# A change to a kernel

A Trainium2 kernel in Tile for eight cores. Each change is traced through the code before it is run; then its result is given, and at the end why.

## The inputs

From the reference program:

~~~python
kernel_name = 'mk_conv_preact_d1_conv_nchw256_r4_c3fd2f'
_drawn_inputs = setup_float32
def setup_float32(seed: int=0):
    np.random.seed(seed)
    _w = jnp.asarray
    def _rec_inputs():
        import jax
        import jax.numpy as jnp
        _gk = jax.random.key(0)
        x = -0.0001732 + 1 * jax.random.normal(jax.random.fold_in(_gk, 1), (8, 64, 48, 48), jnp.float32)
        return x
    x = _rec_inputs()
    def _L0_conv_setup():
        import jax, jax.numpy as jnp
        import numpy as np
        B, IN_C, OUT_C, K, S, H, W = (8, 64, 64, 3, 8, 48, 48)
        key = jax.random.key(0)
        k1, k2, k3, k4, k5 = jax.random.split(key, 5)
        fan_in = IN_C * K * K
        return {'x': jax.random.normal(k1, (B, IN_C, H, W), jnp.float32), 'coupler_w': jax.random.normal(k2, (S, IN_C, 1, 1), jnp.float32) * 0.05, 'coupler_b': jax.random.normal(k3, (S,), jnp.float32) * 0.05, 'weight': jax.random.normal(k4, (OUT_C, IN_C, S, K, K), jnp.float32) * (1.0 / np.sqrt(fan_in)), 'bias': jax.random.normal(k5, (OUT_C,), jnp.float32) * 0.05}
    _L0_conv_all = _L0_conv_setup()
    _L0_conv_in = {k: v for k, v in _L0_conv_all.items() if k in ('coupler_w', 'coupler_b', 'weight', 'bias')}
    del _L0_conv_all
    return {'x': x, 'L0_conv_coupler_w': _L0_conv_in['coupler_w'], 'L0_conv_coupler_b': _L0_conv_in['coupler_b'], 'L0_conv_weight': _L0_conv_in['weight'], 'L0_conv_bias': _L0_conv_in['bias']}
def setup_float32(seed=0):
    import zlib
    import numpy as np
    out = dict(_drawn_inputs(seed))
    spreads = {}
    factors = {'L0_conv_coupler_b': 3.982}
    for name, (base, spread) in spreads.items():
        noise = np.random.default_rng([zlib.crc32(name.encode()), seed]).standard_normal(out[name].shape)
        drawn = base * np.exp(spread * noise) if base else spread * noise
        out[name] = jnp.asarray(drawn.astype(out[name].dtype))
    for name, factor in factors.items():
        out[name] = (out[name] * factor).astype(out[name].dtype)
    return out
def setup_inputs():
    return {k: jnp.asarray(v).astype(jnp.bfloat16) for k, v in setup_float32(0).items()}
~~~

## The kernel

This version passes the check below.

~~~python
import numpy as np
import ml_dtypes
import concourse.bass as bass
import concourse.tile as tile
from concourse import mybir
from concourse.libnrt import PhysicalAddress, get_fabric, logical_to_physical_core_id
AX = ("core_a", "core_b", "hbm")
F32 = mybir.dt.float32
BF16 = mybir.dt.bfloat16
ALU = mybir.AluOpType
ACTF = mybir.ActivationFunctionType
AXX = mybir.AxisListType.X
POOL, SP, PE, ACT, DVE = (
    mybir.EngineType.Pool,
    mybir.EngineType.SP,
    mybir.EngineType.PE,
    mybir.EngineType.Activation,
    mybir.EngineType.DVE,
)
W = 48
HALF = 1152
PAIRS = [(1, 10), (2, 11), (0, 9), (3, 12), (4, 13), (5, 14), (6, 15), (7, 8), (16, 17)]
NP = 2 * len(PAIRS)
CHUNKS = [(0, 3, 2), (3, 2, 2), (5, 2, 2), (7, 2, 1), (16, 2, 1)]
def input_shard_spec():
    return {"x": (AX, None, None, None)}
def _mask(src_logical, dst_logical):
    s = PhysicalAddress.from_phys(logical_to_physical_core_id(src_logical))
    d = PhysicalAddress.from_phys(logical_to_physical_core_id(dst_logical))
    return d, get_fabric().get_dma_mask(s.rid, int(s.se_id), d.rid, int(d.se_id))
def kernel(tc: tile.TileContext, ins: dict, outs: list) -> None:
    nc = tc.nc
    x, cw, cb = ins["x"], ins["L0_conv_coupler_w"], ins["L0_conv_coupler_b"]
    wgt, bias = ins["L0_conv_weight"], ins["L0_conv_bias"]
    out = outs[0]
    p = np.arange(128)
    gm = ((p[:, None] % 64) // 2 == (p[None, :] % 64) // 2).astype(np.float32) * 0.25
    eye = np.zeros((128, 192), np.float32)
    eye[p, 64 + p % 64] = 1.0
    gm_d = nc.inline_tensor(gm, name="group_mean")
    eye_d = nc.inline_tensor(eye.astype(ml_dtypes.bfloat16), name="eyes")
    with (
        tc.sbuf_pool(name="const", bufs=1) as cp,
        tc.tile_pool(name="work", bufs=3) as wp,
        tc.tile_pool(name="cv", bufs=3, space=bass.MemoryType.PSUM) as cvp,
        tc.tile_pool(name="tp", bufs=1, space=bass.MemoryType.PSUM) as tpp,
    ):
        xr = cp.tile([128, 2, HALF], BF16, name="xr")
        wraw = cp.tile([128, 32, 8, 9], BF16, name="wraw")
        gmt = cp.tile([128, 128], F32, name="gmt")
        eyes = cp.tile([128, 192], BF16, name="eyes_sb")
        eye8 = cp.tile([8, 8], BF16, name="eye8")
        cw8 = cp.tile([8, 2, 64], BF16, name="cw8")
        bst = cp.tile([128, 1], BF16, name="bst")
        cbr = cp.tile([1, 8], BF16, name="cbr")
        cb9 = cp.tile([1, 9, 8], BF16, name="cb9")
        ones = cp.tile([1, 128], BF16, name="ones")
        zz = cp.tile([128, 512], BF16, name="zz")
        cwt = cp.tile([128, 8], BF16, name="cwt")
        bsf = cp.tile([128, 1], F32, name="bsf")
        epst = cp.tile([128, 1], F32, name="epst")
        xk = [cp.tile([128, 2, 26, W], BF16, name=f"xk{k}") for k in range(3)]
        res = [cp.tile([64 * h, n * 128], BF16, name=f"res{i}") for i, (_, n, h) in enumerate(CHUNKS)]
        land = [cp.tile([64 * h, 7, n * 128], BF16, name=f"land{i}") for i, (_, n, h) in enumerate(CHUNKS)]
        of = out.rearrange("b c h w -> c b (h w)")
        def psum():
            return cvp.tile([128, 2, 512], F32, name="cv")
        xf = x[0].rearrange("c h w -> c (h w)")
        xh = x[0].rearrange("c (h r) w -> h c (r w)", h=2)
        X1 = 640
        def load_w(eng, e, o):
            eng.dma_start(
                out=wraw[e * 64 : e * 64 + 64, o : o + 16],
                in_=wgt[e * 32 + o : e * 32 + o + 16].rearrange("o i s a b -> i o s (a b)"),
            )
        with tc.manual_schedule(engines={PE, ACT, DVE, SP}):
            nc.vector.memset(zz[:], 0.0)
            nc.vector.memset(epst[:], 1e-5)
            nc.scalar.preload_act_table_set("natural_log_exp_and_others")
            nc.sync.dma_start(out=xr[:, 0, 0:X1], in_=xh[:, :, 0:X1])
            nc.sync.dma_start(out=xr[:, 0, X1:HALF], in_=xh[:, :, X1:HALF])
            nc.scalar.dma_start(out=gmt[:], in_=gm_d[:, :])
            for o in (0, 16):
                load_w(nc.sync, 0, o)
                load_w(nc.scalar, 1, o)
            for e in range(2):
                nc.sync.dma_start(
                    out=xr[e * 64 : e * 64 + 64, 1, :], in_=xf[:, (1 - e) * HALF : (1 - e) * HALF + HALF]
                )
            nc.sync.dma_start(out=eyes[:], in_=eye_d[:, :])
            for e in range(2):
                nc.sync.dma_start(out=bst[e * 64 : e * 64 + 64, :], in_=bias[:].unsqueeze(1))
            nc.gpsimd.dma_start(out=cw8[:], in_=cw.rearrange("s c a b -> s (a b) c").broadcast_to([8, 2, 64]))
            nc.gpsimd.dma_start(out=cbr[:], in_=cb[:].unsqueeze(0))
            nc.gpsimd.memset(eye8[:], 0.0)
            nc.gpsimd.affine_select(
                out=eye8[:],
                in_=eye8[:],
                pattern=[[1, 8]],
                compare_op=ALU.not_equal,
                fill=1.0,
                base=0,
                channel_multiplier=-1,
            )
            nc.gpsimd.memset(ones[:], 1.0)
            nc.gpsimd.memset(xk[0][:, :, :, 0:1], 0.0)
            nc.gpsimd.memset(xk[2][:, :, :, 47:48], 0.0)
            for k in range(3):
                nc.gpsimd.memset(xk[k][0:64, 0, 0, :], 0.0)
                nc.gpsimd.memset(xk[k][0:64, 1, 25, :], 0.0)
                nc.gpsimd.memset(xk[k][64:128, 1, 0, :], 0.0)
                nc.gpsimd.memset(xk[k][64:128, 0, 25, :], 0.0)
            nc.gpsimd.tensor_copy(cb9[:], cbr[:].unsqueeze(1).broadcast_to([1, 9, 8]))
            nc.gpsimd.tensor_copy(bsf[:], bst[:])
            warm = tpp.tile([128, 2, 512], F32, name="warm", tag="tp")
            def spin(n, lhs):
                for _ in range(n):
                    nc.tensor.matmul(warm[:, 0, :], lhs, zz[:], start=True, stop=True)
            spin(9, zz[:, 0:128])
            st = cp.tile([128, 4, 6], F32, name="st")
            for i, (c0, c1) in enumerate(((0, 320), (320, 640), (640, 896), (896, 1152))):
                nc.vector.bn_stats(st[:, i, :], xr[:, 0, c0:c1])
            mv = cp.tile([128, 3], F32, name="mv")
            mvb = cp.tile([128, 1], BF16, name="mvb")
            nc.vector.bn_aggr(mv[:, 0:2], st[:])
            nc.vector.tensor_tensor(mv[:, 2:3], mv[:, 0:1], mv[:, 0:1], op=ALU.mult)
            nc.vector.tensor_copy(mvb[:], mv[:, 0:1])
            sml = psum()
            gp = psum()
            nc.tensor.matmul(
                sml[:, 0, 0:8], cw8[:].rearrange("s d c -> s (d c)"), eye8[:], start=True, stop=True
            )
            nc.tensor.matmul(gp[:, 0, 0:3], gmt[:], mv[:], start=True, stop=True)
            spin(7, mvb[:].broadcast_to([128, 128]))
            nc.vector.tensor_copy(cwt[:], sml[:, 0, 0:8])
            gs = cp.tile([128, 3], F32, name="gs")
            nv = cp.tile([128, 1], F32, name="nv")
            m2e = cp.tile([128, 1], F32, name="m2e")
            lv = cp.tile([128, 1], F32, name="lv")
            rs = cp.tile([128, 1], F32, name="rs")
            nb = cp.tile([128, 1], F32, name="nb")
            nc.vector.tensor_copy(gs[:], gp[:, 0, 0:3])
            nc.vector.scalar_tensor_tensor(
                nv[:], gs[:, 0:1], gs[:, 0:1], gs[:, 1:2], op0=ALU.mult, op1=ALU.subtract
            )
            nc.vector.tensor_tensor(m2e[:], gs[:, 2:3], epst[:], op=ALU.add)
            nc.scalar.activation(lv[:], nv[:], ACTF.Ln, scale=-1.0, bias=m2e[:])
            nc.scalar.activation(rs[:], lv[:], ACTF.Exp, scale=-0.5)
            nc.vector.scalar_tensor_tensor(
                nb[:], gs[:, 0:1], -1.0, rs[:], op0=ALU.mult, op1=ALU.mult
            )
            xr4 = xr[:].rearrange("p b (r w) -> p b r w", w=W)
            def norm(k, b, r0, r1):
                if k == 1:
                    o, i = xk[1][:, b, 1 + r0 : 1 + r1, :], xr4[:, b, r0:r1, :]
                elif k == 0:
                    o, i = xk[0][:, b, 1 + r0 : 1 + r1, 1:48], xr4[:, b, r0:r1, 0:47]
                else:
                    o, i = xk[2][:, b, 1 + r0 : 1 + r1, 0:47], xr4[:, b, r0:r1, 1:48]
                if k == 0:
                    nc.scalar.activation(o, i, ACTF.Identity, scale=rs[:], bias=nb[:])
                else:
                    nc.vector.tensor_scalar(o, i, gs[:, 0:1], rs[:], op0=ALU.subtract, op1=ALU.mult)
            norm(0, 0, 0, 8)
            norm(0, 0, 8, 24)
            norm(1, 0, 0, 24)
            norm(2, 0, 0, 24)
            xflat = [t[:].rearrange("p b r w -> p b (r w)") for t in xk]
            lg = tpp.tile([128, 2, 512], F32, name="lg", tag="tp")
            for h in range(2):
                nc.tensor.matmul(
                    lg[:, h, 0:72], ones[:], cb9[:].rearrange("p g s -> p (g s)"), start=True, stop=False
                )
            for g in range(9):
                for e in range(2):
                    nc.tensor.matmul(
                        lg[:, e, g * 8 : g * 8 + 8],
                        xflat[1][e * 64 : e * 64 + 64, 0, 48 + g * 128 : 48 + g * 128 + 128],
                        cwt[e * 64 : e * 64 + 64, :],
                        start=False,
                        stop=g == 8,
                    )
            B4 = [128, 2, 9, 8]
            l2 = cp.tile(B4, F32, name="l2")
            ee = cp.tile(B4, F32, name="ee")
            s1 = cp.tile(B4, F32, name="s1")
            sel = cp.tile([128, 18, 8], F32, name="sel")
            mx = cp.tile([128, 2, 9], F32, name="mx")
            sm = cp.tile([128, 2, 9], F32, name="sm")
            sm2 = cp.tile([128, 2, 9], F32, name="sm2")
            rc = cp.tile([128, 2, 9], F32, name="rc")
            r2 = cp.tile([128, 2, 9], F32, name="r2")
            sel4 = sel[:].rearrange("p (h g) s -> p h g s", h=2)
            lgv = lg[:, :, 0:72].rearrange("p h (g s) -> p h g s", s=8)
            nc.vector.tensor_reduce(mx[:], lgv, axis=AXX, op=ALU.max)
            nc.vector.tensor_tensor(l2[:], lgv, mx[:].unsqueeze(3).broadcast_to(B4), op=ALU.subtract)
            nc.scalar.activation(ee[:], l2[:], ACTF.Exp)
            norm(1, 1, 0, 24)
            norm(2, 1, 0, 24)
            norm(0, 1, 0, 10)
            norm(0, 1, 10, 24)
            nc.vector.tensor_reduce(sm[:], ee[:], axis=AXX, op=ALU.add)
            nc.vector.reciprocal(rc[:], sm[:])
            nc.vector.tensor_tensor(sm2[:], sm[:], rc[:], op=ALU.mult)
            nc.vector.tensor_tensor(s1[:], ee[:], rc[:].unsqueeze(3).broadcast_to(B4), op=ALU.mult)
            nc.vector.reciprocal(r2[:], sm2[:])
            nc.vector.tensor_tensor(sel4, s1[:], r2[:].unsqueeze(3).broadcast_to(B4), op=ALU.mult)
            for k in (1, 2, 0):
                nc.gpsimd.tensor_copy(xk[k][64:128, 0, 0, :], xk[k][64:128, 1, 24, :])
                nc.gpsimd.tensor_copy(xk[k][64:128, 1, 25, :], xk[k][64:128, 0, 1, :])
                nc.gpsimd.tensor_copy(xk[k][0:64, 1, 0, :], xk[k][0:64, 0, 24, :])
                nc.gpsimd.tensor_copy(xk[k][0:64, 0, 25, :], xk[k][0:64, 1, 1, :])
            def conv_pass(n):
                pair, q = PAIRS[n // 2], n % 2
                cv = psum()
                for i, tap in enumerate((1, 4, 7, 2, 5, 8, 0, 3, 6)):
                    kh, kw = divmod(tap, 3)
                    for e in range(2):
                        b, g = divmod(pair[e ^ q], 9)
                        off = g * 128 + kh * W
                        nc.tensor.matmul(
                            cv[:, e ^ q, 0:256],
                            xflat[kw][e * 64 : e * 64 + 64, b ^ e, off : off + 128],
                            wraw[e * 64 : e * 64 + 64, :, :, tap].rearrange("p o s -> p s o"),
                            start=i == 0,
                            stop=i == 8,
                        )
                return cv
            prod, t1, t2, t3 = {}, {}, {}, {}
            def mul(n, cv):
                i, q = divmod(n, 2)
                ta, tb = PAIRS[i]
                if q == 0:
                    prod[i] = wp.tile([128, 2, 2, 8, 32], BF16, name="prod")
                nc.vector.tensor_tensor(
                    prod[i][:, q],
                    cv[:, :, 0:256].rearrange("p h (s o) -> p h s o", s=8),
                    sel[:, ta : tb + 1 : tb - ta, :].unsqueeze(3).broadcast_to([128, 2, 8, 32]),
                    op=ALU.mult,
                )
            def tree1(i, q0=0, q1=2):
                if q0 == 0:
                    t1[i] = wp.tile([128, 2, 2, 4, 32], BF16, name="t1")
                p_ = prod[i][:, q0:q1].rearrange("p q h s o -> p (q h) s o")
                o_ = t1[i][:, q0:q1].rearrange("p q h s o -> p (q h) s o")
                nc.vector.tensor_tensor(o_, p_[:, :, 0:4], p_[:, :, 4:8], op=ALU.add)
            def tree2(i, q0=0, q1=2):
                if q0 == 0:
                    t2[i] = wp.tile([128, 2, 2, 2, 32], BF16, name="t2")
                p_ = t1[i][:, q0:q1].rearrange("p q h s o -> p (q h) s o")
                o_ = t2[i][:, q0:q1].rearrange("p q h s o -> p (q h) s o")
                nc.vector.tensor_tensor(o_, p_[:, :, 0:2], p_[:, :, 2:4], op=ALU.add)
            def tree3(i, q0=0, q1=2):
                if q0 == 0:
                    t3[i] = wp.tile([128, 4, 32], BF16, name="t3")
                for q in range(q0, q1):
                    dst = t3[i][:, 0:4:3, :] if q == 0 else t3[i][:, 1:3, :]
                    nc.vector.tensor_tensor(dst, t2[i][:, q, :, 0], t2[i][:, q, :, 1], op=ALU.add)
            left = {i: n // (3 - h) for i, (_, n, h) in enumerate(CHUNKS)}
            def emit(i):
                pair = PAIRS[i]
                ci = next(j for j, (a, n, h) in enumerate(CHUNKS) if a <= pair[0] < a + n)
                a, n, halves = CHUNKS[ci]
                tp = tpp.tile([128, 2, 512], F32, name="tp", tag="tp")
                if halves == 2:
                    for h in range(2):
                        for q in range(2):
                            o = pair[0] * 128 + q * 64
                            nc.tensor.matmul(
                                tp[:, q, 0:64],
                                eyes[q * 64 : q * 64 + 64, 64 - 64 * h : 192 - 64 * h],
                                xr[q * 64 : q * 64 + 64, h ^ q, o : o + 64],
                                start=h == 0,
                                stop=False,
                            )
                    for q in range(2):
                        nc.tensor.matmul(
                            tp[:, q, 0:64],
                            t3[i][q * 64 : q * 64 + 64].rearrange("p n o -> p (n o)"),
                            eyes[q * 64 : q * 64 + 64, 64:128],
                            start=False,
                            stop=True,
                        )
                    c0 = (pair[0] - a) * 128
                    nc.scalar.activation(
                        res[ci][:, c0 : c0 + 128].rearrange("p (q n) -> p q n", q=2),
                        tp[:, :, 0:64],
                        ACTF.Identity,
                        bias=bsf[:],
                    )
                else:
                    for h in range(2):
                        b, g = divmod(pair[h], 9)
                        for q in range(2):
                            o = g * 128 + q * 64
                            nc.tensor.matmul(
                                tp[0:64, q, h * 64 : h * 64 + 64],
                                eyes[q * 64 : q * 64 + 64, 64:128],
                                xr[q * 64 : q * 64 + 64, b ^ q, o : o + 64],
                                start=True,
                                stop=False,
                            )
                        for q in range(2):
                            nc.tensor.matmul(
                                tp[0:64, q, h * 64 : h * 64 + 64],
                                t3[i][q * 64 : q * 64 + 64, 2 * h : 2 * h + 2].rearrange("p n o -> p (n o)"),
                                eyes[q * 64 : q * 64 + 64, 64:128],
                                start=False,
                                stop=True,
                            )
                    nc.scalar.activation(
                        res[ci][:].rearrange("p (h q n) -> p q h n", h=2, q=2),
                        tp[0:64, :, 0:128].rearrange("p q (h n) -> p q h n", h=2),
                        ACTF.Identity,
                        bias=bsf[0:64],
                    )
                left[ci] -= 1
                if not left[ci]:
                    for h in range(halves):
                        p0 = h * HALF + a * 128
                        nc.scalar.dma_start(
                            out=of[:, 0, p0 : p0 + n * 128], in_=res[ci][h * 64 : h * 64 + 64]
                        )
            LAG = {8: 0, 10: 1, 11: 2, 12: 3, 13: 4, 14: 5, 16: 6, 17: 7}
            LAST = NP // 2 - 1
            for n in range(NP):
                cv = conv_pass(n)
                if n in LAG:
                    emit_later = LAG[n]
                else:
                    emit_later = None
                i, q = divmod(n, 2)
                mul(n, cv)
                if i < LAST:
                    if q == 0 and i:
                        tree2(i - 1)
                    if q == 1:
                        if i:
                            tree3(i - 1)
                        tree1(i)
                elif q == 0:
                    tree2(i - 1)
                    tree1(i, 0, 1)
                    tree3(i - 1)
                    tree2(i, 0, 1)
                    tree3(i, 0, 1)
                else:
                    tree1(i, 1, 2)
                    tree2(i, 1, 2)
                    tree3(i, 1, 2)
                if emit_later is not None:
                    emit(emit_later)
            emit(LAST)
        with tc.collective(
            replica_groups=[list(range(8))], shared_outs=[t[:] for t in land], sems=len(CHUNKS)
        ) as cc:
            for arm in tc.SwitchCoreId([POOL, SP], n=128):
                r = arm.logical % 8
                base = arm.logical - r
                if not r:
                    cc.wait_entry_barrier(synchronizes=[t[:] for t in land])
                for i, (a, n, halves) in enumerate(CHUNKS):
                    if r:
                        d, mask = _mask(arm.logical, base)
                        cc.remote_dma(
                            land[i][:, r - 1, :],
                            res[i][:],
                            remote_sem=cc.sems[i],
                            pid=d.pnc,
                            routing_id=d.rid,
                            dma_engine_mask=mask,
                        )
                    else:
                        total = sum(_mask(base + k, base)[1].bit_count() for k in range(1, 8))
                        cc.wait_inc(cc.sems[i], total, acquire=[land[i][:]])
                        for h in range(halves):
                            p0 = h * HALF + a * 128
                            nc.sync.dma_start(
                                out=of[:, 1:8, p0 : p0 + n * 128],
                                in_=land[i][h * 64 : h * 64 + 64],
                            )
~~~

## The check

Each version is built for the chip and then run in the instruction-level simulator with its race detector on. The run must end, and the outputs must be finite and agree with the reference within bounds. A version can fail by a data race, a semaphore race, a deadlock, NaN or inf, wrong values, a read of memory that it has not written, or a refusal by the build. The simulator fills memory that was never written with NaN and refuses most reads of bytes that still belong to an earlier tile. Tile gives a tile its slot at its first write; tiles of one tag take their slots in the order in which the code first writes them, while other ready work may be reordered; a deadlock over slots is found when the kernel is built.

## Change 1, to the kernel above

~~~diff
--- before.py
+++ after.py
@@ -21,6 +21,9 @@
 HALF = 1152
 PAIRS = [(1, 10), (2, 11), (0, 9), (3, 12), (4, 13), (5, 14), (6, 15), (7, 8), (16, 17)]
 NP = 2 * len(PAIRS)
+PASSES = [(0, 0), (1, 0), (0, 1), (1, 1)] + [(i, q) for i in range(2, 9) for q in range(2)]
+X1, NA = 704, 320
+ND = HALF - NA
 CHUNKS = [(0, 3, 2), (3, 2, 2), (5, 2, 2), (7, 2, 1), (16, 2, 1)]
 def input_shard_spec():
     return {"x": (AX, None, None, None)}
@@ -34,14 +37,14 @@
     wgt, bias = ins["L0_conv_weight"], ins["L0_conv_bias"]
     out = outs[0]
     p = np.arange(128)
-    gm = ((p[:, None] % 64) // 2 == (p[None, :] % 64) // 2).astype(np.float32) * 0.25
+    gm = ((p[:, None] % 64) // 2 == (p[None, :] % 64) // 2).astype(np.float32) * (0.25 * ND / HALF)
     eye = np.zeros((128, 192), np.float32)
     eye[p, 64 + p % 64] = 1.0
     gm_d = nc.inline_tensor(gm, name="group_mean")
     eye_d = nc.inline_tensor(eye.astype(ml_dtypes.bfloat16), name="eyes")
     with (
         tc.sbuf_pool(name="const", bufs=1) as cp,
-        tc.tile_pool(name="work", bufs=3) as wp,
+        tc.tile_pool(name="work", bufs=4) as wp,
         tc.tile_pool(name="cv", bufs=3, space=bass.MemoryType.PSUM) as cvp,
         tc.tile_pool(name="tp", bufs=1, space=bass.MemoryType.PSUM) as tpp,
     ):
@@ -67,7 +70,6 @@
             return cvp.tile([128, 2, 512], F32, name="cv")
         xf = x[0].rearrange("c h w -> c (h w)")
         xh = x[0].rearrange("c (h r) w -> h c (r w)", h=2)
-        X1 = 640
         def load_w(eng, e, o):
             eng.dma_start(
                 out=wraw[e * 64 : e * 64 + 64, o : o + 16],
@@ -78,7 +80,7 @@
             nc.vector.memset(epst[:], 1e-5)
             nc.scalar.preload_act_table_set("natural_log_exp_and_others")
             nc.sync.dma_start(out=xr[:, 0, 0:X1], in_=xh[:, :, 0:X1])
-            nc.sync.dma_start(out=xr[:, 0, X1:HALF], in_=xh[:, :, X1:HALF])
+            nc.scalar.dma_start(out=xr[:, 0, X1:HALF], in_=xh[:, :, X1:HALF])
             nc.scalar.dma_start(out=gmt[:], in_=gm_d[:, :])
             for o in (0, 16):
                 load_w(nc.sync, 0, o)
@@ -117,10 +119,16 @@
                 for _ in range(n):
                     nc.tensor.matmul(warm[:, 0, :], lhs, zz[:], start=True, stop=True)
             spin(9, zz[:, 0:128])
-            st = cp.tile([128, 4, 6], F32, name="st")
-            for i, (c0, c1) in enumerate(((0, 320), (320, 640), (640, 896), (896, 1152))):
-                nc.vector.bn_stats(st[:, i, :], xr[:, 0, c0:c1])
+            st = cp.tile([128, 2, 6], F32, name="st")
             mv = cp.tile([128, 3], F32, name="mv")
+            at = cp.tile([128, 3], F32, name="at")
+            junk = cp.tile([128, NA], BF16, name="junk")
+            nc.gpsimd.memset(at[:, 2:3], 0.0)
+            xa = xr[:, 0, X1 - NA : X1]
+            nc.scalar.activation(junk[:], xa, ACTF.Square, scale=float(ND**-0.5), accum_out=at[:, 1:2])
+            nc.scalar.activation(junk[:], xa, ACTF.Identity, scale=1.0 / ND, accum_out=at[:, 0:1])
+            nc.vector.bn_stats(st[:, 0, :], xr[:, 0, 0 : X1 - NA])
+            nc.vector.bn_stats(st[:, 1, :], xr[:, 0, X1:HALF])
             mvb = cp.tile([128, 1], BF16, name="mvb")
             nc.vector.bn_aggr(mv[:, 0:2], st[:])
             nc.vector.tensor_tensor(mv[:, 2:3], mv[:, 0:1], mv[:, 0:1], op=ALU.mult)
@@ -130,7 +138,8 @@
             nc.tensor.matmul(
                 sml[:, 0, 0:8], cw8[:].rearrange("s d c -> s (d c)"), eye8[:], start=True, stop=True
             )
-            nc.tensor.matmul(gp[:, 0, 0:3], gmt[:], mv[:], start=True, stop=True)
+            nc.tensor.matmul(gp[:, 0, 0:3], gmt[:], at[:], start=True, stop=False)
+            nc.tensor.matmul(gp[:, 0, 0:3], gmt[:], mv[:], start=False, stop=True)
             spin(7, mvb[:].broadcast_to([128, 128]))
             nc.vector.tensor_copy(cwt[:], sml[:, 0, 0:8])
             gs = cp.tile([128, 3], F32, name="gs")
@@ -139,16 +148,13 @@
             lv = cp.tile([128, 1], F32, name="lv")
             rs = cp.tile([128, 1], F32, name="rs")
             nb = cp.tile([128, 1], F32, name="nb")
+            nc.vector.scalar_tensor_tensor(
+                nv[:], gp[:, 0, 0:1], gp[:, 0, 0:1], gp[:, 0, 1:2], op0=ALU.mult, op1=ALU.subtract
+            )
+            nc.vector.tensor_tensor(m2e[:], gp[:, 0, 2:3], epst[:], op=ALU.add)
             nc.vector.tensor_copy(gs[:], gp[:, 0, 0:3])
-            nc.vector.scalar_tensor_tensor(
-                nv[:], gs[:, 0:1], gs[:, 0:1], gs[:, 1:2], op0=ALU.mult, op1=ALU.subtract
-            )
-            nc.vector.tensor_tensor(m2e[:], gs[:, 2:3], epst[:], op=ALU.add)
             nc.scalar.activation(lv[:], nv[:], ACTF.Ln, scale=-1.0, bias=m2e[:])
             nc.scalar.activation(rs[:], lv[:], ACTF.Exp, scale=-0.5)
-            nc.vector.scalar_tensor_tensor(
-                nb[:], gs[:, 0:1], -1.0, rs[:], op0=ALU.mult, op1=ALU.mult
-            )
             xr4 = xr[:].rearrange("p b (r w) -> p b r w", w=W)
             def norm(k, b, r0, r1):
                 if k == 1:
@@ -160,10 +166,13 @@
                 if k == 0:
                     nc.scalar.activation(o, i, ACTF.Identity, scale=rs[:], bias=nb[:])
                 else:
-                    nc.vector.tensor_scalar(o, i, gs[:, 0:1], rs[:], op0=ALU.subtract, op1=ALU.mult)
+                    eng = nc.gpsimd if (k, b) == (2, 1) else nc.vector
+                    eng.tensor_scalar(o, i, gs[:, 0:1], rs[:], op0=ALU.subtract, op1=ALU.mult)
+            norm(1, 0, 0, 24)
+            nc.vector.scalar_tensor_tensor(
+                nb[:], gs[:, 0:1], -1.0, rs[:], op0=ALU.mult, op1=ALU.mult
+            )
             norm(0, 0, 0, 8)
-            norm(0, 0, 8, 24)
-            norm(1, 0, 0, 24)
             norm(2, 0, 0, 24)
             xflat = [t[:].rearrange("p b r w -> p b (r w)") for t in xk]
             lg = tpp.tile([128, 2, 512], F32, name="lg", tag="tp")
@@ -195,6 +204,7 @@
             nc.vector.tensor_reduce(mx[:], lgv, axis=AXX, op=ALU.max)
             nc.vector.tensor_tensor(l2[:], lgv, mx[:].unsqueeze(3).broadcast_to(B4), op=ALU.subtract)
             nc.scalar.activation(ee[:], l2[:], ACTF.Exp)
+            norm(0, 0, 8, 24)
             norm(1, 1, 0, 24)
             norm(2, 1, 0, 24)
             norm(0, 1, 0, 10)
@@ -211,9 +221,9 @@
                 nc.gpsimd.tensor_copy(xk[k][0:64, 1, 0, :], xk[k][0:64, 0, 24, :])
                 nc.gpsimd.tensor_copy(xk[k][0:64, 0, 25, :], xk[k][0:64, 1, 1, :])
             def conv_pass(n):
-                pair, q = PAIRS[n // 2], n % 2
+                pair, q = PAIRS[PASSES[n][0]], PASSES[n][1]
                 cv = psum()
-                for i, tap in enumerate((1, 4, 7, 2, 5, 8, 0, 3, 6)):
+                for i, tap in enumerate((1, 4, 7, 2, 5, 8, 0, 3, 6) if n < 2 else (1, 4, 7, 0, 3, 6, 2, 5, 8)):
                     kh, kw = divmod(tap, 3)
                     for e in range(2):
                         b, g = divmod(pair[e ^ q], 9)
@@ -228,10 +238,13 @@
                 return cv
             prod, t1, t2, t3 = {}, {}, {}, {}
             def mul(n, cv):
-                i, q = divmod(n, 2)
+                i, q = PASSES[n]
                 ta, tb = PAIRS[i]
                 if q == 0:
                     prod[i] = wp.tile([128, 2, 2, 8, 32], BF16, name="prod")
+                    t1[i] = wp.tile([128, 2, 2, 4, 32], BF16, name="t1")
+                    t2[i] = wp.tile([128, 2, 2, 2, 32], BF16, name="t2")
+                    t3[i] = wp.tile([128, 4, 32], BF16, name="t3")
                 nc.vector.tensor_tensor(
                     prod[i][:, q],
                     cv[:, :, 0:256].rearrange("p h (s o) -> p h s o", s=8),
@@ -239,20 +252,14 @@
                     op=ALU.mult,
                 )
             def tree1(i, q0=0, q1=2):
-                if q0 == 0:
-                    t1[i] = wp.tile([128, 2, 2, 4, 32], BF16, name="t1")
                 p_ = prod[i][:, q0:q1].rearrange("p q h s o -> p (q h) s o")
                 o_ = t1[i][:, q0:q1].rearrange("p q h s o -> p (q h) s o")
                 nc.vector.tensor_tensor(o_, p_[:, :, 0:4], p_[:, :, 4:8], op=ALU.add)
             def tree2(i, q0=0, q1=2):
-                if q0 == 0:
-                    t2[i] = wp.tile([128, 2, 2, 2, 32], BF16, name="t2")
                 p_ = t1[i][:, q0:q1].rearrange("p q h s o -> p (q h) s o")
                 o_ = t2[i][:, q0:q1].rearrange("p q h s o -> p (q h) s o")
                 nc.vector.tensor_tensor(o_, p_[:, :, 0:2], p_[:, :, 2:4], op=ALU.add)
             def tree3(i, q0=0, q1=2):
-                if q0 == 0:
-                    t3[i] = wp.tile([128, 4, 32], BF16, name="t3")
                 for q in range(q0, q1):
                     dst = t3[i][:, 0:4:3, :] if q == 0 else t3[i][:, 1:3, :]
                     nc.vector.tensor_tensor(dst, t2[i][:, q, :, 0], t2[i][:, q, :, 1], op=ALU.add)
@@ -308,12 +315,13 @@
                                 start=False,
                                 stop=True,
                             )
-                    nc.scalar.activation(
-                        res[ci][:].rearrange("p (h q n) -> p q h n", h=2, q=2),
-                        tp[0:64, :, 0:128].rearrange("p q (h n) -> p q h n", h=2),
-                        ACTF.Identity,
-                        bias=bsf[0:64],
-                    )
+                    rv = res[ci][:].rearrange("p (h q n) -> p h q n", h=2, q=2)
+                    tv = tp[0:64, :, 0:128].rearrange("p q (h n) -> p h q n", h=2)
+                    nc.scalar.activation(rv[:, 0], tv[:, 0], ACTF.Identity, bias=bsf[0:64])
+                    if i == LAST:
+                        nc.vector.tensor_scalar(rv[:, 1], tv[:, 1], bsf[0:64], None, op0=ALU.add)
+                    else:
+                        nc.scalar.activation(rv[:, 1], tv[:, 1], ACTF.Identity, bias=bsf[0:64])
                 left[ci] -= 1
                 if not left[ci]:
                     for h in range(halves):
@@ -321,35 +329,39 @@
                         nc.scalar.dma_start(
                             out=of[:, 0, p0 : p0 + n * 128], in_=res[ci][h * 64 : h * 64 + 64]
                         )
-            LAG = {8: 0, 10: 1, 11: 2, 12: 3, 13: 4, 14: 5, 16: 6, 17: 7}
+            LAG = {7: 0, 8: 1, 9: 2, 10: 3, 12: 4, 14: 5, 16: 6, 17: 7}
             LAST = NP // 2 - 1
             for n in range(NP):
                 cv = conv_pass(n)
-                if n in LAG:
-                    emit_later = LAG[n]
-                else:
-                    emit_later = None
-                i, q = divmod(n, 2)
+                i, q = PASSES[n]
                 mul(n, cv)
-                if i < LAST:
-                    if q == 0 and i:
-                        tree2(i - 1)
-                    if q == 1:
-                        if i:
-                            tree3(i - 1)
-                        tree1(i)
-                elif q == 0:
+                if n == 3:
+                    tree1(0)
+                    tree1(1)
+                elif n == 4:
+                    tree2(0)
+                    tree2(1)
+                elif n == 5:
+                    tree3(0)
+                    tree3(1)
+                    tree1(2)
+                elif n == NP - 2:
                     tree2(i - 1)
                     tree1(i, 0, 1)
                     tree3(i - 1)
                     tree2(i, 0, 1)
+                elif n == NP - 1:
                     tree3(i, 0, 1)
-                else:
                     tree1(i, 1, 2)
                     tree2(i, 1, 2)
                     tree3(i, 1, 2)
-                if emit_later is not None:
-                    emit(emit_later)
+                elif n > 5 and q == 0:
+                    tree2(i - 1)
+                elif n > 5:
+                    tree3(i - 1)
+                    tree1(i)
+                if n in LAG:
+                    emit(LAG[n])
             emit(LAST)
         with tc.collective(
             replica_groups=[list(range(8))], shared_outs=[t[:] for t in land], sems=len(CHUNKS)
~~~

### Trace

1. Hunks in order.
 - Constants: `PASSES` reorders the passes to (0,0),(1,0),(0,1),(1,1), then by pair. `X1=704`, `NA=320`, `ND=832`.
 - `gm` is scaled by `0.25*ND/HALF`. Pool `work` goes from 3 to 4 slots per tag.
 - The second `xr` load moves from SP to ACT.
 - Statistics: two `bn_stats`, plus two ACT passes with `accum_out` into `at`, with `junk` as scrap.
 - `gp` gets two fp32 matmuls, `at` then `mv`.
 - `nv` and `m2e` now read `gp` in PSUM directly. `nb` moves later.
 - `norm` order changes, and `norm(2,1,...)` moves to GpSimd.
 - Tap order changes for n≥2. Tile calls for `t1..t3` move into `mul`.
 - The half-chunk evacuation splits in two, with DVE on the last one.
 - `LAG` and the tree dispatch change.

2. Do the loads cover what is read? SP writes `xr[:,0,0:704]` and ACT writes 704:1152. The pieces read are ACT 384:704, DVE 0:384 and DVE 704:1152. That is 320+384+448=1152, with no gap or overlap. Tile orders each read after its load.

3. Is the arithmetic equal to the old one? DVE gives mean_D and var_D over 832 elements, and `mv[:,2]`=mean_D². ACT gives col 0 = ΣA x/832. For col 1, Square of x·832^-0.5 sums to ΣA x²/832, and col 2 is the Pool memset's 0. Times 0.25·832/1152, `gp` col 0 is the group mean and cols 1+2 are E[x²]. The intended `nv`=mean²−col1 and `m2e`=col2+eps then make `Ln(-nv+m2e)` = ln(var+eps). The algebra is right provided every operand is really read.

4. Who writes `at` before the matmul? Col 2 is written by Pool, cols 0 and 1 by the two activations; all three are tracked writes. `junk` is written twice by ACT and never read. The fp32 accumulator output goes to an fp32 tile.

5. The accumulation in `gp`: the first matmul has `start=True, stop=False`, and the second `start=False` on the same columns 0:3. `sml` is a different tile and `spin` writes `warm`, so nothing clears the bits between them. By the Trainium skill's PSUM page the second adds where the bit is set. Sound.

6. Operands of the moved DVE instruction:
 `nc.vector.scalar_tensor_tensor(nv[:], gp[:, 0, 0:1], gp[:, 0, 0:1], gp[:, 0, 1:2], op0=ALU.mult, op1=ALU.subtract)`.
 `gp = psum()` comes from `cvp`, which is PSUM. The first input `gp[:,0,0:1]` is a tensor stream, the middle one is a [P,1] pointer scalar, and the last `gp[:,0,1:2]` is a second tensor stream. The old line read `gs`, in SBUF, for all three. Is this legal? The Trainium skill (PSUM, engine access) says a VectorE instruction may take at most one tensor input from PSUM; pointer scalars are exempt, and given two the chip reads the second as zeros. Even with the scalar discounted, two tensor inputs remain. The `tensor_copy(gs...)` now stands after this line and does not help it. The rule is broken on every schedule.

7. What would follow if it were let through with chip behaviour? The second input is 0, so `nv`=mean². Then Ln takes mean_D²-term − mean² + eps, tiny or possibly negative, and the normalisation is ruined. A builder check for operand legality would act before that. The printed lines do not show that check.

8. `m2e`: `tensor_tensor(m2e, gp[:,0,2:3], epst)` has one PSUM input and one SBUF input. Legal.

9. `norm(2,1)` on GpSimd reads `xr`, `gs` and `rs`, all SBUF, and writes `xk[2]` in SBUF, so no PSUM is involved. Tile supplies the waits for the later halo copies on Pool. `nb` is written before `norm(0,0,0,8)`, its first reader. `norm(0,0,8,24)` precedes every conv read in program order.

10. Pass order. Pass (1,0) has pair (2,11): for e=0 block 0, for e=1 b=1 and b^e=0, also block 0. Pass (0,1): e=0 takes tile 10, block 1, and e=1 takes tile 1, block 1. So block 1 is first needed at n=2. The permuted taps remain nine distinct values, with start on the first and stop on the last.

11. Trees by hand.
 - n=0 and n=1 allocate `prod[0]` and `prod[1]`. n=3 runs tree1(0) and tree1(1), after all four muls.
 - n=4: tree2(0),(1). n=5: tree3(0),(1) and tree1(2). n=6: tree2(2). n=7: tree3(2) and tree1(3).
 - n=15: tree3(6), tree1(7). n=16: tree2(7), tree1(8,0,1), tree3(7), tree2(8,0,1). n=17: tree3(8,0,1), then tree1, tree2, tree3 for q=1.
 Each input is written before it is read.

12. `t3` slots against `LAG`: t3(0),(1) are written at n=5, (2) at 7, (3) at 9, (4) at 11, (5) at 13, (6) at 15, (7) at 16. Emits are 0 at 7, 1 at 8, 2 at 9, 3 at 10, 4 at 12, 5 at 14, 6 at 16, 7 at 17, each after its tree3. t3(4) at n=11 reuses slot 0, released by emit 0 at n=7, and t3(8) reuses that of t3(4), emitted at 12. `prod[4]` at n=8 follows tree1(0) at n=3. No cycle. The early `tile()` calls take no slot until the first write.

13. PSUM slots in `cvp`: `sml` is freed by the `cwt` copy and `gp` by the `gs` copy, both ahead of the muls on DVE. Fine.

14. The last evacuation: ACT reads `tv[:,0]` while DVE reads `tv[:,1]`, in the same two banks. Reads against reads collide on the chip, but Tile serialises a same-bank pair of engines within one tensor. `rv[:,0]` and `rv[:,1]` are disjoint columns 0:128 and 128:256 of `res`, and both precede its DMA. `LAST` is bound before the first `emit` call.

15. Weighing: statistics algebra, tree order, slots and banks all hold. The single fault is the `nv` instruction with two tensor inputs in PSUM, certain on every schedule and met as soon as operands are checked. The forecast is a refusal by the build; if no check exists there, wrong values or NaN from the zeroed operand are next likely.

Verdict before the run: the build refuses it (chance of passing: 12 in 100).

### Result

The version was refused by the build.

~~~text
ValueError: I-215: both tensor inputs of this Vector instruction are in PSUM, and the engine takes the second as zeros. Copy one of them to SBUF first
I-215 was traced at kernel.py:185
~~~

## Trying a fix

Step 6 found this fault: I-215 at kernel.py:185 names the `nv` instruction, whose two tensor inputs `gp[:, 0, 0:1]` and `gp[:, 0, 1:2]` are both in PSUM. `tensor_scalar` takes one tensor and two pointer scalars, which keeps the direct PSUM read.

~~~diff
--- before.py
+++ after.py
@@ -149,5 +149,5 @@
             rs = cp.tile([128, 1], F32, name="rs")
             nb = cp.tile([128, 1], F32, name="nb")
-            nc.vector.scalar_tensor_tensor(
+            nc.vector.tensor_scalar(
                 nv[:], gp[:, 0, 0:1], gp[:, 0, 0:1], gp[:, 0, 1:2], op0=ALU.mult, op1=ALU.subtract
             )
~~~

The instruction now streams one PSUM tensor; the other two operands are fp32 pointer scalars, which the Trainium skill's PSUM page exempts. It still computes mean times mean minus column 1, and no tile or slot changes. The `m2e`, `mul` and `l2` instructions each have one PSUM input. The risks are a refusal of scalars in PSUM, or a fault that the refusal hid in the accumulator outputs or the GpSimd `norm`. A pass is likely. Chance of passing: 82 in 100.

The patched version passed the check.

The run confirms that the build accepts two pointer scalars in PSUM and that the outputs agree with the reference within the bounds. The patched version was not run on a chip. The patch cures the fault for the check: only one tensor input in PSUM is left, and `nv` keeps its formula. It gives up no part of the change and adds no copy. No hunk was run alone, so none is proven by itself.

## Why change 1 failed

The rule that step 6 cites decides the case: a Vector instruction may take at most one tensor input from PSUM, and pointer scalars are not counted. Before the change, `tensor_copy(gs[:], gp[:, 0, 0:3])` ran first and the `nv` instruction read `gs`, in SBUF, for all its inputs. Both pointer scalars of the new call are F32, as two of them must share a dtype.

On a chip. The build refuses this version, so no program exists and nothing reaches a chip.

The trace in hindsight. The forecast of a refusal was right, and step 6 decided it by sorting the three operands into tensor, scalar, tensor. Step 7 left open whether the builder checks this: "The printed lines do not show that check". The message settles that; step 7's numerical consequence was not run. Step 8's claim that `m2e` has one PSUM input holds, since the patched version keeps that line. The pass of the patched version agrees in the simulator with steps 3, 5, 11 and 12, on statistics, accumulation, tree order and slots.

To carry over. When a change puts an input of a Vector instruction in PSUM, count its tensor inputs there, leaving out pointer scalars; more than one breaks the rule: `scalar_tensor_tensor` has two tensor inputs, `tensor_scalar` one.
